# Cross-attention with residual, layer norm and a top-2 mixture-of-experts feed-forward

A Trainium2 kernel in Tile, and a series of changes to it. Each change is traced through the code, then its result is given.

The kernel runs cross-attention over four batches of 512 tokens, splitting matmul operands for TensorE into a rounded high part and a low remainder. A `fill` plan interleaves the next batch's preparation and the earlier units' layer norm and routing with the sixteen attention tiles. Routing builds a table of token numbers per expert and 128-row block; GpSimd gathers those rows from `scr` and adds the weighted results into `out` by accumulating DMA. The experts run as a software pipeline of `stage1`, `stage2` and `stage3` over jobs of two blocks, with weights in the tags `w0` and `w1`, hidden tiles in the ring `t2k`, and PSUM in the tags `A`, `B`, `C` and `R`. Four overflow blocks are unrolled and any further ones run in `For_i`; Tile's slots and generated semaphores order the engines.

## The inputs

The reference program's inputs, by name, type and shape:

~~~text
x: float32 [4, 512, 256]
ctx_768: float32 [4, 512, 192]
L0_xattn_Wq: float32 [256, 256]
L0_xattn_bq: float32 [256]
L0_xattn_Wk: float32 [192, 256]
L0_xattn_bk: float32 [256]
L0_xattn_Wv: float32 [192, 256]
L0_xattn_bv: float32 [256]
L0_ffn_Wr: float32 [8, 256]
L0_ffn_W1: float32 [8, 1024, 256]
L0_ffn_b1: float32 [8, 1024]
L0_ffn_W2: float32 [8, 256, 1024]
L0_ffn_b2: float32 [8, 256]
~~~

## The kernel

This version passes the check below.

~~~python
from contextlib import ExitStack
import numpy as np
import concourse.bass as bass
import concourse.tile as tile
from concourse import mybir
from concourse.bass import ds
from concourse.masks import make_identity
from concourse._compat import with_exitstack
F32 = mybir.dt.float32
F32R = mybir.dt.float32r
F16 = mybir.dt.float16
I32 = mybir.dt.int32
AF = mybir.ActivationFunctionType
ALU = mybir.AluOpType
AX = mybir.AxisListType
P = 128
NB, S, D, C = 4, 512, 256, 192
H = 256
E, M = 8, 1024
NTOK = NB * S
EPS = 1e-5
NOV = 4
MAXOV = 32
ROW = D + E
RSQRT_MAGIC = float(0x5F3759DF)
EARLY = (0, 1)
OROW_POOL = (0, 1)
OBLK_POOL = ()
NOH = 8
NRING = 15
HOT = 100
VL_POOL = False
TCKW = dict(schedule_with_timeline_sim=True)
@with_exitstack
def tile_xattn_moe(ctx: ExitStack, tc: tile.TileContext, x, ctx_t, w_q, w_v,
                   w1, b1, w2, b2, out):
    nc = tc.nc
    sync, act, dve, pool, pe = nc.sync, nc.scalar, nc.vector, nc.gpsimd, nc.tensor
    const = ctx.enter_context(tc.tile_pool(name="const", bufs=1))
    ring = ctx.enter_context(tc.tile_pool(name="ring", bufs=NRING))
    sm = ctx.enter_context(tc.tile_pool(name="sm", bufs=3))
    wraw = ctx.enter_context(tc.tile_pool(name="wraw", bufs=3))
    wsp = [ctx.enter_context(tc.tile_pool(name="wspa", bufs=8)), None]
    ffn = ctx.enter_context(tc.tile_pool(name="ffn", bufs=2))
    dram = ctx.enter_context(tc.tile_pool(name="dram", bufs=1, space=bass.MemoryType.DRAM))
    ps = ctx.enter_context(tc.tile_pool(name="ps", bufs=2, space=bass.MemoryType.PSUM))
    ps1 = ctx.enter_context(tc.tile_pool(name="ps1", bufs=1, space=bass.MemoryType.PSUM))
    attn = ExitStack()
    ab = attn.enter_context(tc.tile_pool(name="ab", bufs=2))
    ab1 = attn.enter_context(tc.tile_pool(name="ab1", bufs=1))
    def f32(ap):
        return ap.bitcast(F32)
    def mm_hl(o, pairs):
        n = len(pairs)
        for i, (l, r) in enumerate(pairs):
            pe.matmul(o, l, r, start=(i == 0), stop=(i == n - 1))
    def t2k(name, dt=F32R):
        return ring.tile([P, 512], dt, name=name, tag="t2k")
    xts, crs = {}, {}
    def load_x(b):
        xts[b] = ab.tile([P, 4, D], F32, name=f"xt{b}", tag="xt", bufs=4)
        for h in range(2) if b == 0 else (slice(0, 4),):
            ts_ = slice(2 * h, 2 * h + 2) if b == 0 else h
            sync.dma_start(xts[b][:, ts_, :], x[b, :, ts_, :])
    def load_c(b):
        cr = wraw.tile([P, 1024], F32, name=f"cr{b}", tag="raw")
        sync.dma_start(cr, ctx_t[b])
        crs[b] = cr
    load_x(0)
    wq_all = const.tile([P, 2 * D + 2 * (C + 1) + 2 + 2 * E], F32, name="wq_all")
    sync.dma_start(wq_all, w_q)
    o = 2 * D
    wq_sb = wq_all[:, 0:o].rearrange("p (k i) -> p k i", k=2)
    ka_sb = wq_all[:, o:o + 2 * (C + 1)].rearrange("p (k i) -> p k i", k=2)
    o += 2 * (C + 1)
    bq_sb = wq_all[:, o:o + 2]
    wr_sb = wq_all[:, o + 2:o + 2 + 2 * E].rearrange("p (k e) -> p k e", k=2)
    load_c(0)
    stv = wraw.tile([P, 1024], F32, name="stv", tag="raw")
    wv1, wv2, wvb = stv[:, 0:H], stv[:, H:2 * H], stv[:, 2 * H:3 * H]
    sync.dma_start(stv[:, 0:3 * H], w_v)
    for b in range(1, NB):
        load_x(b)
    b1_sb = const.tile([P, E, 8], F32, name="b1_sb")
    sync.dma_start(b1_sb, b1.rearrange("e p m -> p e m"))
    ident = const.tile([P, P], F32, name="ident")
    make_identity(nc, ident)
    iota_c = const.tile([P, P], F32, name="iota_c")
    pool.iota(iota_c, [[1, P]], base=0, channel_multiplier=0, allow_small_or_imprecise_dtypes=True)
    iota_p = const.tile([P, 1], F32, name="iota_p")
    pool.iota(iota_p, [[0, 1]], base=0, channel_multiplier=1, allow_small_or_imprecise_dtypes=True)
    tokid = const.tile([P, 16], F32, name="tokid")
    pool.iota(tokid, [[P, 16]], base=1, channel_multiplier=1, allow_small_or_imprecise_dtypes=True)
    bh = const.tile([P, 2, C + 1], F32R, name="bh")
    bl = const.tile([P, 2, C + 1], F32R, name="bl")
    tb = const.tile([P, 2], F32, name="tb")
    v1h = const.tile([P, H], F32R, name="v1h")
    v1l = const.tile([P, H], F32R, name="v1l")
    v4 = const.tile([P, H], F32R, name="v4")
    v5 = const.tile([P, H], F32R, name="v5")
    SC = 1.0 / 16.0
    def setup_b():
        for i in range(2):
            pb = ps.tile([P, 512], F32, name=f"pb{i}", tag="C")
            for k in range(2):
                pe.matmul(pb[:, 0:C + 1], wq_sb[:, k, i * P:(i + 1) * P], ka_sb[:, k, :],
                          start=(k == 0), stop=(k == 1))
            act.mul(bh[:, i, :], pb[:, 0:C + 1], SC)
            dve.scalar_tensor_tensor(bl[:, i, :], pb[:, 0:C + 1], SC, f32(bh[:, i, :]), op0=ALU.mult, op1=ALU.subtract)
        pbb = ps.tile([P, 512], F32, name="pbb", tag="C")
        for k in range(2):
            pe.matmul(pbb[:, 0:1], ka_sb[:, k, 0:P], bq_sb[:, k:k + 1], start=(k == 0), stop=(k == 1))
        for k in range(2):
            pe.matmul(pbb[0:65, 1:2], ka_sb[:, k, P:C + 1], bq_sb[:, k:k + 1], start=(k == 0), stop=(k == 1))
        dve.tensor_scalar(tb[:, 0:1], pbb[:, 0:1], SC, None, op0=ALU.mult)
        dve.tensor_scalar(tb[0:65, 1:2], pbb[0:65, 1:2], SC, None, op0=ALU.mult)
    def setup_v():
        act.copy(v1h, wv1)
        pool.tensor_tensor(v1l, wv1, f32(v1h), op=ALU.subtract)
        act.copy(v4, wv2)
        act.copy(v5[0:64], wv2[0:64])
        pool.tensor_tensor(v4[64:128], wv2[64:128], f32(v4[64:128]), op=ALU.subtract)
        pool.memset(f32(v5[64:128]), 0.0)
        act.copy(v5[64:65], wvb[64:65])
        wvh = stv[:, 3 * H:4 * H].bitcast(F32R)
        act.copy(wvh[96:97], wvb[96:97])
        pool.tensor_tensor(v5[96:97], wvb[96:97], f32(wvh[96:97]), op=ALU.subtract)
    c5s, q5s = [], []
    for i in range(2):
        q5 = const.tile([P, S], F32R, name=f"q5_{i}")
        pool.memset(f32(q5[64:128]), 0.0)
        q5s.append(q5)
        c5 = const.tile([P, S], F32R, name=f"c5_{i}")
        pool.memset(f32(c5[64:128]), 0.0)
        pool.memset(f32(c5[64:65]), 1.0)
        pool.memset(f32(c5[96:97]), 1.0)
        c5s.append(c5)
    def rstd_of(var, n):
        v = sm.tile([P, n], F32, name=f"rs_v{n}")
        dve.tensor_scalar(v, var, EPS, None, op0=ALU.add)
        it = sm.tile([P, n], I32, name=f"rs_i{n}")
        dve.tensor_scalar(it, v.bitcast(I32), 1, None, op0=ALU.logical_shift_right)
        y = sm.tile([P, n], F32, name=f"rs_y{n}")
        dve.tensor_scalar(y.bitcast(I32), it, -1.0, RSQRT_MAGIC, op0=ALU.mult, op1=ALU.add)
        for _ in range(3):
            t = sm.tile([P, n], F32, name=f"rs_t{n}")
            dve.scalar_tensor_tensor(t, v, -0.5, y, op0=ALU.mult, op1=ALU.mult)
            u = sm.tile([P, n], F32, name=f"rs_u{n}")
            dve.tensor_tensor(u, t, y, op=ALU.mult)
            y2 = sm.tile([P, n], F32, name=f"rs_y{n}")
            dve.scalar_tensor_tensor(y2, u, 1.5, y, op0=ALU.add, op1=ALU.mult)
            y = y2
        return y
    def ln_stats(mv, t, src):
        st = sm.tile([P, 6], F32, name="ln_st")
        dve.bn_stats(st, src)
        dve.bn_aggr(mv[:, t, :], st)
    def ln_scale(mv, n, pl, nm):
        r0 = rstd_of(mv[:, :, 1], n)
        r = pl.tile([P, n], F32, name=f"{nm}_r")
        dve.tensor_copy(r, r0)
        nmr = pl.tile([P, n], F32, name=f"{nm}_m")
        dve.scalar_tensor_tensor(nmr, mv[:, :, 0], -1.0, r, op0=ALU.mult, op1=ALU.mult)
        return r, nmr
    def ln_apply(eng, dst, src, r, nmr, i):
        if eng is act:
            act.activation(dst, src, AF.Identity, bias=nmr[:, i:i + 1], scale=r[:, i:i + 1])
        else:
            eng.tensor_scalar(dst, src, r[:, i:i + 1], nmr[:, i:i + 1], op0=ALU.mult, op1=ALU.add)
    ln1 = {}
    def ln1_stats(bs, nm):
        mv = const.tile([P, 4 * len(bs), 2], F32, name=f"ln1mv{nm}")
        for i, b in enumerate(bs):
            for t in range(4):
                ln_stats(mv, 4 * i + t, xts[b][:, t, :])
        r, nmr = ln_scale(mv, 4 * len(bs), const, f"ln1{nm}")
        for i, b in enumerate(bs):
            ln1[b] = (r, nmr, 4 * i)
    bt = {b: {} for b in range(NB)}
    def prep_norm(b):
        xn = ab1.tile([P, 4, D], F32, name="xn")
        r, nmr, o = ln1[b]
        for t in range(4):
            ln_apply(dve if b == 0 and t % 2 else act, xn[:, t, :], xts[b][:, t, :], r, nmr, o + t)
        bt[b]["xn"] = xn
    def prep_c(b):
        cr = crs[b]
        c1, c2 = cr[:, 0:S], cr[:, S:2 * S]
        c1h = ab.tile([P, S], F32R, name="c1h")
        c1l = ab.tile([P, S], F32R, name="c1l")
        c4 = ab.tile([P, S], F32R, name="c4")
        c5 = c5s[b % 2]
        act.copy(c1h, c1)
        pool.tensor_tensor(c1l, c1, f32(c1h), op=ALU.subtract)
        act.copy(c4, c2)
        pool.tensor_tensor(c5[0:64], c2[0:64], f32(c4[0:64]), op=ALU.subtract)
        bt[b]["c"] = (c1h, c1l, c4, c5)
    def prep_xT(b):
        xn = bt[b]["xn"]
        xh = ab1.tile([P, 2, S], F32R, name="xh")
        xl = ab1.tile([P, 2, S], F32R, name="xl")
        for k in range(2):
            pt = ps.tile([P, 512], F32, name="pt", tag="B")
            for t in range(4):
                pe.transpose(pt[:, t * P:(t + 1) * P], xn[:, t, k * P:(k + 1) * P], ident)
            act.copy(xh[:, k, :], pt)
            dve.tensor_tensor(xl[:, k, :], pt, f32(xh[:, k, :]), op=ALU.subtract)
        bt[b]["xT"] = (xh, xl)
    def prep_v(b, gs=(0, 1)):
        c1h, c1l, c4, c5 = bt[b]["c"]
        bt[b].setdefault("v", [])
        for g in gs:
            vh, vl = t2k("vh"), t2k("vl")
            pv = ps.tile([P, 512], F32, name="pv", tag="A", bufs=3)
            for j in range(2):
                kt = slice((2 * g + j) * P, (2 * g + j + 1) * P)
                mm_hl(pv[:, j * H:(j + 1) * H],
                      [(c1h[:, kt], v1h), (c1l[:, kt], v1h), (c1h[:, kt], v1l), (c4[:, kt], v4),
                       (c5[0:97, kt], v5[0:97])])
            act.copy(vh, pv)
            if VL_POOL:
                vf = ab.tile([P, S], F32, name="vf")
                act.copy(vf, pv)
                pool.tensor_tensor(vl, vf, f32(vh), op=ALU.subtract)
            else:
                dve.tensor_tensor(vl, pv, f32(vh), op=ALU.subtract)
            for j in range(2):
                bt[b]["v"].append((vh[:, j * H:(j + 1) * H], vl[:, j * H:(j + 1) * H]))
    def prep_qa(b):
        xh, xl = bt[b]["xT"]
        q1h, q1l = t2k("q1h"), t2k("q1l")
        prs = [(bh, xh), (bl, xh), (bh, xl)]
        pa = ps.tile([P, 512], F32, name="pa", tag="A", bufs=3)
        mm_hl(pa, [(l[:, k, 0:P], r[:, k, :]) for k in range(2) for l, r in prs])
        act.activation(q1h, pa, AF.Identity, bias=tb[:, 0:1])
        dve.scalar_tensor_tensor(q1l, pa, tb[:, 0:1], f32(q1h), op0=ALU.add, op1=ALU.subtract)
        bt[b]["q"] = (q1h, q1l)
    def prep_qc(b):
        xh, xl = bt[b]["xT"]
        prs = [(bh, xh), (bl, xh), (bh, xl)]
        q4, q5 = t2k("q4"), q5s[b % 2]
        pc = ps.tile([P, 512], F32, name="pc", tag="A", bufs=3)
        mm_hl(pc[0:65], [(l[:, k, P:C + 1], r[:, k, :]) for k in range(2) for l, r in prs])
        act.activation(q5[0:65], pc[0:65], AF.Identity, bias=tb[0:65, 1:2])
        dve.scalar_tensor_tensor(q4[64:128], pc[0:64], tb[0:64, 1:2], f32(q5[0:64]), op0=ALU.add, op1=ALU.subtract)
        act.activation(q4[0:64], pc[0:64], AF.Identity, bias=tb[0:64, 1:2])
        dve.scalar_tensor_tensor(q5[96:97], pc[64:65], tb[64:65, 1:2], f32(q5[64:65]), op0=ALU.add, op1=ALU.subtract)
        bt[b]["q"] += (q4, q5)
    at = {}
    units = [(b, 0, 4) for b in range(NB - 1)] + [(NB - 1, 0, 2), (NB - 1, 2, 2)]
    unit_of = {(u[0], t): u for u in units for t in range(u[1], u[1] + u[2])}
    un = {u: {} for u in units}
    def scores(b, t):
        q1h, q1l, q4, q5 = bt[b]["q"]
        c1h, c1l, c4, c5 = bt[b]["c"]
        q = slice(t * P, (t + 1) * P)
        pss = ps.tile([P, 512], F32, name="pss", tag="A", bufs=3)
        mm_hl(pss, [(q1h[:, q], c1h), (q1l[:, q], c1h), (q1h[:, q], c1l), (q4[:, q], c4),
                    (q5[0:97, q], c5[0:97])])
        nmx = sm.tile([P, 1], F32, name="nmx")
        dve.tensor_reduce(nmx, pss, AX.X, ALU.max, negate=True)
        pr = ab.tile([P, S], F32, name="pr", tag="pr", bufs=3)
        sume = sm.tile([P, 1], F32, name="sume")
        act.activation(pr, pss, AF.Exp, bias=nmx, accum_out=sume)
        rs = sm.tile([P, 1], F32, name="rs")
        dve.reciprocal(rs, sume)
        at[b, t] = (pr, rs)
    def attend_t(b, t):
        pr, rs = at.pop((b, t))
        pp = ps.tile([P, 512], F32, name="pp", tag="B")
        for k in range(4):
            pe.transpose(pp[:, k * P:(k + 1) * P], pr[:, k * P:(k + 1) * P], ident)
        ph = ab.tile([P, S], F32R, name="ph", tag="ph", bufs=3)
        pl = ab.tile([P, S], F32R, name="pl")
        act.copy(ph, pp)
        dve.tensor_tensor(pl, pp, f32(ph), op=ALU.subtract)
        at[b, t] = (ph, pl, rs)
    def attend_v(b, t):
        ph, pl, rs = at.pop((b, t))
        po = ps.tile([P, 512], F32, name="po", tag="C")
        prs = []
        for k in range(4):
            vh, vl = bt[b]["v"][k]
            z = slice(k * P, (k + 1) * P)
            prs += [(ph[:, z], vh), (pl[:, z], vh), (ph[:, z], vl)]
        mm_hl(po[:, 0:H], prs)
        xt = xts[b]
        dve.scalar_tensor_tensor(xt[:, t, :], po[:, 0:H], rs, xt[:, t, :], op0=ALU.mult, op1=ALU.add)
        u = unit_of[b, t]
        if "mv" not in un[u]:
            un[u]["mv"] = sm.tile([P, u[2], 2], F32, name=f"ln2_mv{u[2]}")
        ln_stats(un[u]["mv"], t - u[1], xt[:, t, :])
    base = const.tile([P, E], F32, name="base")
    dve.tensor_scalar(base, iota_c[:, 0:E], 2048.0, None, op0=ALU.mult)
    pad_p = const.tile([P, 1], F32, name="pad_p")
    dve.tensor_scalar(pad_p, iota_p, float(1 - P), None, op0=ALU.add)
    iota16 = const.tile([P, P], F16, name="iota16")
    dve.tensor_copy(iota16, iota_c)
    tri = const.tile([P, P], F16, name="tri")
    dve.tensor_scalar(tri, iota_c, iota_p, None, op0=ALU.is_gt)
    tri32 = const.tile([P, P], F32, name="tri32")
    dve.tensor_scalar(tri32, iota_c, iota_p, None, op0=ALU.is_gt)
    ones16 = const.tile([P, P], F16, name="ones16")
    pool.memset(ones16, 1.0)
    cst_p = const.tile([P, P], F32, name="cst_p")
    dve.tensor_scalar(cst_p, iota_c, 0.0, iota_p, op0=ALU.mult, op1=ALU.add)
    pr8 = ps1.tile([P, 512], F32, name="pr8", tag="R")
    tbl = pr8[:, 384:512]
    val = const.tile([P, P], F32, name="val")
    idx = const.tile([P, P], I32, name="idx")
    idxA = const.tile([P, 16], I32, name="idxA")
    scr = dram.tile([P + NTOK, ROW], F32, name="scr")
    def zero_rows():
        zero = wraw.tile([P, 1024], F32, name="zero", tag="raw")[:, 0:ROW]
        pool.memset(zero, 0.0)
        sync.dma_start(scr[0:P, :], zero)
        sync.dma_start(out[0:P, :], zero[:, 0:D])
    def post_norm(u, eng):
        b, t0, n = u
        xt = xts[b]
        r0 = P + b * S + t0 * P
        sync.dma_start(out[r0:r0 + n * P, :].rearrange("(t p) d -> p t d", p=P), xt[:, t0:t0 + n, :])
        r, nmr = ln_scale(un[u]["mv"], n, sm, f"ln2_{n}")
        xr = ab1.tile([P, n, D], F32, name=f"xr{n}", tag="xr", bufs=2)
        for t in range(n):
            ln_apply(eng, xr[:, t, :], xt[:, t0 + t, :], r, nmr, t)
        sync.dma_start(scr[r0:r0 + n * P, 0:D].rearrange("(t p) d -> p t d", p=P), xr)
        un[u]["xr"] = xr
    def post_router(u):
        b, t0, n = u
        xr = un[u]["xr"]
        x2T = [ab.tile([P, n * P], F32, name=f"x2T{k}", tag="ph", bufs=3) for k in range(2)]
        for k in range(2):
            pt2 = ps.tile([P, 512], F32, name="pt2", tag="B")
            for t in range(n):
                pe.transpose(pt2[:, t * P:(t + 1) * P], xr[:, t, k * P:(k + 1) * P], ident)
            act.copy(x2T[k], pt2[:, 0:n * P])
        un[u]["x2T"] = x2T
    def post_logits(u):
        b, t0, n = u
        x2T = un[u]["x2T"]
        for t in range(n):
            g = 4 * b + t0 + t
            for k in range(2):
                pe.matmul(pr8[:, g * E:(g + 1) * E], x2T[k][:, t * P:(t + 1) * P], wr_sb[:, k, :],
                          start=(k == 0), stop=(k == 1))
    def to_index(dst, v, n):
        z = sm.tile([P, n], F32, name=f"ix_z{n}", bufs=1)
        dve.tensor_scalar(z, v, 0.0, pad_p, op0=ALU.is_equal, op1=ALU.mult)
        z2 = sm.tile([P, n], F32, name=f"ix_w{n}", bufs=1)
        dve.tensor_tensor(z2, z, v, op=ALU.add)
        dve.tensor_scalar(dst, z2, float(P - 1), None, op0=ALU.add)
    rt, oht = {}, {}
    def route_top(u):
        nt, g0 = u[2], 4 * u[0] + u[1]
        lg = pr8[:, g0 * E:(g0 + nt) * E].rearrange("p (t e) -> p t e", e=E)
        def bc(ap):
            return ap.unsqueeze(2).to_broadcast([P, nt, E])
        def t3(name, dt=F32):
            return sm.tile([P, nt, E], dt, name=f"{name}_{nt}", bufs=1)
        def t2(name):
            return sm.tile([P, nt], F32, name=f"{name}_{nt}", bufs=1)
        v8, i8 = t3("v8"), sm.tile([P, nt, E], mybir.dt.uint32, name=f"i8_{nt}", bufs=1)
        for t in range(nt):
            dve.max(v8[:, t, :], lg[:, t, :])
            dve.max_index(i8[:, t, :], v8[:, t, :], lg[:, t, :])
        oh = sm.tile([P, nt, 2, E], F32, name=f"oh_{nt}", bufs=1)
        for j in range(2):
            dve.tensor_tensor(oh[:, :, j, :], iota_c[:, 0:E].unsqueeze(1).to_broadcast([P, nt, E]),
                              i8[:, :, j:j + 1].to_broadcast([P, nt, E]), op=ALU.is_equal)
        msk = t3("msk", F16)
        dve.tensor_tensor(msk, oh[:, :, 0, :], oh[:, :, 1, :], op=ALU.add)
        rt[u] = (oh, msk, v8, t3, t2, bc)
    def route_weights(u):
        nt, g0 = u[2], 4 * u[0] + u[1]
        oh, msk, v8, t3, t2, bc = rt[u]
        d = t3("d")
        dve.tensor_tensor(d, v8, v8[:, :, 0:1].to_broadcast([P, nt, E]), op=ALU.subtract)
        ex = t3("ex")
        act.activation(ex, d, AF.Exp)
        se = t2("se")
        dve.tensor_reduce(se, ex, AX.X, ALU.add)
        rse = t2("rse")
        dve.reciprocal(rse, se)
        pk = sm.tile([P, nt, 2], F32, name=f"pk_{nt}", bufs=1)
        dve.tensor_tensor(pk, ex[:, :, 0:2], rse.unsqueeze(2).to_broadcast([P, nt, 2]), op=ALU.mult)
        den = t2("den")
        dve.tensor_tensor(den, pk[:, :, 0], pk[:, :, 1], op=ALU.add)
        rden = t2("rden")
        dve.reciprocal(rden, den)
        a1, a2 = t3("d"), t3("ex")
        for j, a in enumerate((a1, a2)):
            g = t2(f"g{j}")
            dve.tensor_tensor(g, pk[:, :, j], rden, op=ALU.mult)
            dve.tensor_tensor(a, oh[:, :, j, :], bc(g), op=ALU.mult)
        wt = t3("wt")
        dve.tensor_tensor(wt, a1, a2, op=ALU.add)
        r0 = P + g0 * P
        sync.dma_start(scr[r0:r0 + nt * P, D:ROW].rearrange("(t p) d -> p t d", p=P), wt)
    def route_rank(u):
        nt, msk = u[2], rt[u][1]
        mf = msk.rearrange("p t e -> p (t e)")
        rk = pr8[:, 128:128 + nt * E]
        for j in range(nt):
            pe.matmul(rk[:, j * E:nt * E], ones16 if j else tri, mf[:, 0:(nt - j) * E],
                      start=(j == 0), stop=(j == nt - 1))
        cn = pr8[:, 256:256 + E]
        for j in range(nt):
            pe.matmul(cn, ones16, mf[:, j * E:(j + 1) * E], start=(j == 0), stop=(j == nt - 1))
    def route_slots(u):
        nt, g0 = u[2], 4 * u[0] + u[1]
        oh, msk, _, t3, _, _ = rt[u]
        rk, cn = pr8[:, 128:128 + nt * E], pr8[:, 256:256 + E]
        sl = t3("sl")
        dve.tensor_tensor(sl, rk.rearrange("p (t e) -> p t e", e=E), base.unsqueeze(1).to_broadcast([P, nt, E]), op=ALU.add)
        so = sm.tile([P, nt, 2, E], F32, name=f"so_{nt}", bufs=1)
        dve.tensor_tensor(so, oh, sl.unsqueeze(2).to_broadcast([P, nt, 2, E]), op=ALU.mult)
        s2 = sm.tile([P, nt, 2], F32, name=f"s2_{nt}", bufs=1)
        dve.tensor_reduce(s2, so, AX.X, ALU.add)
        si = sm.tile([P, 2 * nt], I32, name=f"si_{nt}", bufs=1)
        dve.tensor_copy(si, s2.rearrange("p t a -> p (t a)"))
        ri = sm.tile([P, 2 * nt], I32, name=f"ri_{nt}", bufs=1)
        dve.tensor_scalar(ri, si, 127, None, op0=ALU.bitwise_and)
        bi = sm.tile([P, 2 * nt], I32, name=f"bi_{nt}", bufs=1)
        dve.tensor_scalar(bi, si, 7, None, op0=ALU.logical_shift_right)
        rf = sm.tile([P, 2 * nt], F32, name=f"rf_{nt}", bufs=1)
        dve.tensor_copy(rf, ri)
        bf = sm.tile([P, 2 * nt], F32, name=f"bf_{nt}", bufs=1)
        dve.tensor_copy(bf, bi)
        dve.tensor_tensor(base, cn, base, op=ALU.add)
        if u == units[NB - 2]:
            for e in EARLY:
                dve.tensor_scalar(base[:, e:e + 1], base[:, e:e + 1], 2048.0 * e + 256.0, None, op0=ALU.max)
        ohs = []
        for t in range(nt):
            for j in range(2):
                c, g = 2 * t + j, g0 + t
                orow = sm.tile([P, P], F16, name="orow", bufs=NOH)
                (pool if u[0] in OROW_POOL else dve).tensor_scalar(orow, iota16, rf[:, c:c + 1], None, op0=ALU.is_equal)
                oblk = sm.tile([P, P], F16, name="oblk", bufs=NOH)
                (pool if u[0] in OBLK_POOL else dve).tensor_scalar(oblk, iota16, bf[:, c:c + 1], tokid[:, g:g + 1],
                                                                   op0=ALU.is_equal, op1=ALU.mult)
                ohs.append((orow, oblk))
        oht[u] = ohs
    def route_table(u):
        ohs = oht[u]
        mm_hl(tbl, ohs)
        if u == units[0]:
            dve.tensor_copy(val, tbl)
        else:
            dve.tensor_tensor(val, tbl, val, op=ALU.add)
        if u == units[NB - 2]:
            iA = idxA.rearrange("p (e j) -> p e j", j=2)
            for i, e in enumerate(EARLY):
                to_index(iA[:, i, :], val[:, 16 * e:16 * e + 2], 2)
        if u == units[-1]:
            to_index(idx, val, P)
    w1v = w1.rearrange("e p k m -> e p (k m)")
    w2v = w2.rearrange("e p k m -> e p (k m)")
    def wtile(name, i, dt=F32R):
        return wsp[i].tile([P, 1024], dt, name=name, tag=f"w{i}", bufs=8)
    def weights(e, lo=dve):
        o = []
        for n in range(4):
            r = wraw.tile([P, 1024], F32, name=f"wr{n}", tag="raw")
            src = (w1v, w2v)[n // 2]
            sync.dma_start(r, src[e, :, (n % 2) * 1024:(n % 2 + 1) * 1024])
            h, l = wtile(f"wh{n}", e % 2), wtile(f"wl{n}", e % 2)
            for i in range(2):
                z = slice(i * 512, (i + 1) * 512)
                act.copy(h[:, z], r[:, z])
                lo.tensor_tensor(l[:, z], r[:, z], f32(h[:, z]), op=ALU.subtract)
            o.append((h, l))
        return o
    def gather(ixs, rows=NTOK):
        xgs = []
        for j, ix in enumerate(ixs):
            xg = ffn.tile([P, ROW], F32, name=f"xg{j}", tag="xg", bufs=6)
            pool.indirect_dma_start(xg[:], None, scr[0:P + rows, :], bass.IndirectOffsetOnAxis(ap=ix, axis=0))
            xgs.append(xg)
        return xgs
    def fetch(e, ixs, b2b, rows=NTOK):
        return dict(e=e, ixs=ixs, b2b=b2b, xgs=gather(ixs, rows))
    def stage1(jb):
        jb["ws"] = ws[jb["e"]]
        px = ps.tile([P, 2, 256], F32, name="px", tag="B")
        for j, xg in enumerate(jb["xgs"]):
            for k in range(2):
                pe.transpose(px[:, k, j * P:(j + 1) * P], xg[:, k * P:(k + 1) * P], ident)
        gh = ffn.tile([P, 2, 256], F32R, name="gxh")
        gl = ffn.tile([P, 2, 256], F32R, name="gxl")
        act.copy(gh, px)
        dve.tensor_tensor(gl, px, f32(gh), op=ALU.subtract)
        jb.update(gh=gh, gl=gl, wcols=[])
        for xg in jb["xgs"]:
            wc = sm.tile([P, 1], F32, name="wc", bufs=6)
            pool.tensor_copy(wc, xg[:, D + jb["e"]:D + jb["e"] + 1])
            jb["wcols"].append(wc)
    def stage2(jb, gs=(0, 1, 2, 3)):
        e, xh, xl = jb["e"], jb["gh"], jb["gl"]
        jb.setdefault("h", [])
        for g in gs:
            phh = ps.tile([P, 2, 256], F32, name="phh", tag="A", bufs=3)
            for i in range(2):
                m = slice((2 * g + i) * P, (2 * g + i + 1) * P)
                mm_hl(phh[:, i, :], [(w[:, m], r[:, k, :]) for k in range(2)
                                     for w, r in ((jb["ws"][k][0], xh), (jb["ws"][k][1], xh), (jb["ws"][k][0], xl))])
            gg = ffn.tile([P, 2, 256], F32, name="gg")
            for i in range(2):
                act.activation(gg[:, i, :], phh[:, i, :], AF.Gelu, bias=b1_sb[:, e, 2 * g + i:2 * g + i + 1])
            hh = t2k("hh").rearrange("p (a b) -> p a b", a=2)
            hl = t2k("hl").rearrange("p (a b) -> p a b", a=2)
            dve.tensor_copy(hh, gg)
            dve.tensor_tensor(hl, gg, f32(hh), op=ALU.subtract)
            jb["h"].append((hh, hl))
    def finish(py, ix, wcol, b2b):
        y = ffn.tile([P, H], F32, name="y", bufs=3)
        dve.tensor_tensor(y, py, b2b, op=ALU.add)
        yw = y
        dve.tensor_scalar(yw, y, wcol, None, op0=ALU.mult)
        pool.indirect_dma_start(out[:], bass.IndirectOffsetOnAxis(ap=ix, axis=0), yw[:], None, compute_op=ALU.add)
    def stage3(jb, js=(0, 1)):
        for j in js:
            t = slice(j * P, (j + 1) * P)
            py = ps.tile([P, 512], F32, name="py", tag="C")
            prs = []
            for m in range(8):
                (hh, hl), (wh, wl) = jb["h"][m // 2], jb["ws"][2 + m // 4]
                r = slice((m % 4) * H, (m % 4 + 1) * H)
                prs += [(hh[:, m % 2, t], wh[:, r]), (hl[:, m % 2, t], wh[:, r]), (hh[:, m % 2, t], wl[:, r])]
            mm_hl(py[:, 0:H], prs)
            finish(py[:, 0:H], jb["ixs"][j], jb["wcols"][j], jb["b2b"])
    def load_b2(src):
        b2b = ffn.tile([P, H], F32, name="b2b", bufs=2)
        sync.dma_start(b2b, src.to_broadcast([P, H]))
        return b2b
    def ov_list():
        pv = ps1.tile([P, 512], F32, name="pv_t", tag="R")
        pe.transpose(pv[:, 0:P], val, ident)
        vT = const.tile([P, P], F32, name="vT")
        dve.tensor_copy(vT, pv[:, 0:P])
        ci = const.tile([P, 1], I32, name="ov_ci")
        dve.tensor_copy(ci, iota_p)
        cj = const.tile([P, 1], I32, name="ov_cj")
        dve.tensor_scalar(cj, ci, 15, None, op0=ALU.bitwise_and)
        cf = const.tile([P, 1], F32, name="ov_cf")
        dve.tensor_copy(cf, cj)
        ge = const.tile([P, 1], F32, name="ov_ge")
        dve.tensor_scalar(ge, cf, 3.5, None, op0=ALU.is_gt)
        vd = const.tile([P, 1], F32, name="ov_vd")
        dve.scalar_tensor_tensor(vd, vT[:, 0:1], 0.0, ge, op0=ALU.is_gt, op1=ALU.mult)
        pe.matmul(pv[:, 128:129], tri32, vd, start=True, stop=True)
        pos = const.tile([P, 1], F32, name="ov_pos")
        dve.tensor_copy(pos, pv[:, 128:129])
        oh = const.tile([P, MAXOV], F32, name="ov_oh")
        dve.tensor_scalar(oh, iota_c[:, 0:MAXOV], pos, vd, op0=ALU.is_equal, op1=ALU.mult)
        pe.matmul(pv[:, 160:160 + MAXOV], vT, oh, start=True, stop=True)
        pe.matmul(pv[:, 200:200 + MAXOV], cst_p, oh, start=True, stop=True)
        ones32 = const.tile([P, P], F32, name="ov_ones")
        dve.memset(ones32, 1.0)
        pe.matmul(pv[:, 240:241], ones32, vd, start=True, stop=True)
        vo = const.tile([P, MAXOV], F32, name="ov_val")
        dve.tensor_copy(vo, pv[:, 160:160 + MAXOV])
        ixo = const.tile([P, MAXOV], I32, name="ov_ix")
        to_index(ixo, vo, MAXOV)
        ec = const.tile([P, MAXOV + 1], I32, name="ov_ec")
        dve.tensor_copy(ec[:, 0:MAXOV], pv[:, 200:200 + MAXOV])
        dve.tensor_copy(ec[:, MAXOV:MAXOV + 1], pv[:, 240:241])
        ee = const.tile([P, MAXOV], I32, name="ov_ee")
        dve.tensor_scalar(ee, ec[:, 0:MAXOV], 4, None, op0=ALU.logical_shift_right)
        ef = const.tile([P, MAXOV], F32, name="ov_ef")
        dve.tensor_copy(ef, ee)
        return ixo, ee, ef, ec
    def ov_load(ix, ereg, efc, i):
        wp = []
        for n in range(4):
            r = wtile(f"ow{n}", i, F32)
            src = (w1v, w2v)[n // 2]
            sync.dma_start(r, src[ds(ereg, 1), :, (n % 2) * 1024:(n % 2 + 1) * 1024].rearrange("o p f -> p (o f)"))
            wp.append(r)
        b1t = ffn.tile([P, 8], F32, name="ov_b1", bufs=NOV)
        sync.dma_start(b1t, b1[ds(ereg, 1)].rearrange("o p m -> p (o m)"))
        return dict(ix=ix, wp=wp, b1t=b1t, b2b=load_b2(b2[ds(ereg, 1), :]), efc=efc)
    def ov_1(jb):
        (xg,) = gather([jb["ix"]])
        px = ps.tile([P, 2, P], F32, name="px", tag="B")
        for k in range(2):
            pe.transpose(px[:, k, :], xg[:, k * P:(k + 1) * P], ident)
        xT = ffn.tile([P, 2, P], F32, name="ov_xT")
        act.copy(xT, px)
        wc8 = ffn.tile([P, E], F32, name="ov_w8")
        dve.scalar_tensor_tensor(wc8, iota_c[:, 0:E], jb["efc"], xg[:, D:ROW], op0=ALU.is_equal, op1=ALU.mult)
        wcol = ffn.tile([P, 1], F32, name="ov_wc", bufs=NOV)
        dve.tensor_reduce(wcol, wc8, AX.X, ALU.add)
        jb.update(xT=xT, wcol=wcol)
    def ov_2(jb):
        wp, xT, b1t = jb["wp"], jb["xT"], jb["b1t"]
        gg = [t2k(f"ov_g{g}", F32).rearrange("p (a b) -> p a b", a=4) for g in range(2)]
        for g in range(2):
            ph = ps.tile([P, 4, P], F32, name="ph_o", tag="A", bufs=3)
            for i in range(4):
                m = slice((4 * g + i) * P, (4 * g + i + 1) * P)
                mm_hl(ph[:, i, :], [(wp[k][:, m], xT[:, k, :]) for k in range(2)])
            for i in range(4):
                act.activation(gg[g][:, i, :], ph[:, i, :], AF.Gelu, bias=b1t[:, 4 * g + i:4 * g + i + 1])
        jb["g"] = gg
    def ov_3(jb):
        gg, wp = jb["g"], jb["wp"]
        py = ps.tile([P, 512], F32, name="py", tag="C")
        mm_hl(py[:, 0:H], [(gg[m // 4][:, m % 4, :], wp[2 + m // 4][:, (m % 4) * H:(m % 4 + 1) * H]) for m in range(8)])
        finish(py[:, 0:H], jb["ix"], jb["wcol"], jb["b2b"])
    ws, b2s = {}, {}
    def take(e, h):
        c = e * 16 + 2 * h
        return fetch(e, [idx[:, c:c + 1], idx[:, c + 1:c + 2]], b2s[e])
    def hot(f, *a):
        with tc.high_priority(offset=HOT):
            f(*a)
    tiles = [(b, t) for b in range(NB) for t in range(4)]
    ln1_stats([0], "a")
    setup_b()
    prep_c(0)
    setup_v()
    prep_norm(0)
    prep_v(0, (0,))
    prep_xT(0)
    prep_qa(0)
    prep_qc(0)
    load_c(1)
    ln1_stats([1], "b")
    prep_v(0, (1,))
    scores(0, 0)
    scores(0, 1)
    prep_norm(1)
    prep_c(1)
    prep_xT(1)
    ln1_stats([2, 3], "c")
    zero_rows()
    fill = {(b, t, i): [] for b in range(NB) for t in range(4) for i in (0, 1, 2)}
    def plan(b, t, i, f, *a):
        fill[b, t, i].append((f, a))
    for b in range(NB - 1):
        n, u = b + 1, units[b]
        plan(b, 0, 1, prep_qa, n)
        plan(b, 1, 1, prep_qc, n)
        plan(b, 2, 1, prep_v, n, (0,))
        plan(b, 3, 2, prep_v, n, (1,))
        if b + 2 < NB:
            plan(b, 2, 0, load_c, b + 2)
            plan(b, 2, 0, prep_norm, b + 2)
            plan(b, 3, 1, prep_c, b + 2)
            plan(b, 3, 1, prep_xT, b + 2)
        plan(n, 0, 0, post_norm, u, pool)
        if n < NB - 1:
            plan(n, 1, 2, post_router, u)
            plan(n, 2, 2, post_logits, u)
            plan(n, 2, 2, route_top, u)
            plan(n, 3, 2, route_weights, u)
            plan(n + 1, 0, 1, route_rank, u)
            plan(n + 1, 0, 1, route_slots, u)
            plan(n + 1, 2, 1, route_table, u)
    def w0():
        b2s[0] = load_b2(b2[0:1, :])
        ws[0] = weights(0, pool)
    plan(2, 1, 0, w0)
    u = units[NB - 2]
    plan(3, 0, 2, post_router, u)
    plan(3, 1, 1, post_logits, u)
    plan(3, 1, 2, hot, route_top, u)
    plan(3, 2, 2, route_weights, u)
    plan(3, 2, 2, hot, route_rank, u)
    plan(3, 2, 2, hot, route_slots, u)
    plan(3, 2, 0, post_norm, units[-2], act)
    plan(3, 3, 1, post_router, units[-2])
    plan(3, 3, 2, hot, route_table, u)
    for b in range(NB):
        for t in range(4):
            g = 4 * b + t
            for f, a in fill[b, t, 0]:
                f(*a)
            hot(attend_t, b, t)
            if g + 2 < 16:
                hot(scores, *tiles[g + 2])
            for f, a in fill[b, t, 1]:
                f(*a)
            hot(attend_v, b, t)
            for f, a in fill[b, t, 2]:
                f(*a)
    ua, ub = units[-2:]
    j0 = fetch(0, [idxA[:, 0:1], idxA[:, 1:2]], b2s[0], rows=(NB - 1) * S)
    b2s[1] = load_b2(b2[1:2, :])
    j1 = fetch(1, [idxA[:, 2:3], idxA[:, 3:4]], b2s[1], rows=(NB - 1) * S)
    post_norm(ub, act)
    post_logits(ua)
    route_top(ua)
    route_rank(ua)
    route_slots(ua)
    route_weights(ua)
    post_router(ub)
    post_logits(ub)
    attn.close()
    wsp[1] = ctx.enter_context(tc.tile_pool(name="wspb", bufs=8))
    hot(route_top, ub)
    stage1(j0)
    stage2(j0, (0, 1))
    ws[1] = weights(1)
    route_table(ua)
    hot(route_rank, ub)
    hot(route_slots, ub)
    hot(route_weights, ub)
    stage2(j0, (2, 3))
    stage1(j1)
    hot(route_table, ub)
    stage2(j1)
    stage3(j0)
    order = [(0, 1), (1, 1)] + [(e, h) for e in range(2, E) for h in range(2)]
    fetched = []
    def fetch_next():
        if order:
            e, h = order.pop(0)
            if e not in b2s:
                b2s[e] = load_b2(b2[e:e + 1, :])
            fetched.append(take(e, h))
            fetched[-1]["h_"] = h
    for _ in range(3):
        fetch_next()
    ixo, ee, ef, ec = ov_list()
    spe = [mybir.EngineType.SP]
    why = "an expert's number, below 8 by construction"
    regs = [nc.values_load(ee[0:1, j:j + 1], engines=spe, min_val=0, max_val=E - 1,
                           skip_runtime_bounds_check_because=why) for j in range(NOV)]
    ovs = []
    def ov_next(i):
        j = len(ovs)
        ovs.append(ov_load(ixo[:, j:j + 1], regs[j], ef[:, j:j + 1], i))
    prev = j1
    cur = fetched.pop(0)
    stage1(cur)
    while cur is not None:
        fetch_next()
        e, h = cur["e"], cur["h_"]
        if e == 1 or (h == 1 and 1 < e < E - 1):
            ws[e + 1] = weights(e + 1)
        if e == E - 1:
            ov_next(0)
        new = fetched.pop(0) if fetched else None
        stage2(cur)
        if new is not None:
            stage1(new)
        else:
            ov_1(ovs[0])
        stage3(prev)
        prev, cur = cur, new
    ov_2(ovs[0])
    stage3(prev)
    for j in range(NOV):
        if j + 2 < NOV:
            ov_next(1)
        if j + 1 < NOV:
            ov_1(ovs[j + 1])
            ov_2(ovs[j + 1])
        ov_3(ovs[j])
    n_ov = nc.values_load(ec[0:1, MAXOV:MAXOV + 1], min_val=0, max_val=MAXOV,
                          skip_runtime_bounds_check_because="at most 32 blocks by construction")
    with tc.For_i(NOV, n_ov, 1) as i:
        ixc = ffn.tile([P, 1], I32, name="lp_ix")
        dve.tensor_copy(ixc, ixo[:, ds(i, 1)])
        efc = ffn.tile([P, 1], F32, name="lp_ef")
        dve.tensor_copy(efc, ef[:, ds(i, 1)])
        ereg = nc.values_load(ee[0:1, ds(i, 1)], engines=spe, min_val=0, max_val=E - 1,
                              skip_runtime_bounds_check_because=why)
        jb = ov_load(ixc[:, 0:1], ereg, efc, 0)
        ov_1(jb)
        ov_2(jb)
        ov_3(jb)
def _layouts(i):
    f = lambda n: np.asarray(i[n])
    rows = lambda a: a.reshape(2, P, -1).transpose(1, 0, 2).reshape(P, -1)
    ka = np.concatenate([f("L0_xattn_Wk"), f("L0_xattn_bk")[None]], 0)
    wv, ct = f("L0_xattn_Wv"), f("ctx_768").transpose(0, 2, 1)
    bv = np.zeros((P, H), np.float32)
    bv[64] = bv[96] = f("L0_xattn_bv")
    return {
        "x": f("x").reshape(NB, 4, P, D).transpose(0, 2, 1, 3),
        "ctx_t": np.concatenate([ct[:, :P], np.concatenate([ct[:, P:], ct[:, P:]], 1)], 2),
        "w_q": np.concatenate([rows(f("L0_xattn_Wq").T), rows(ka.T), rows(f("L0_xattn_bq")), rows(f("L0_ffn_Wr").T)], 1),
        "w_v": np.concatenate([wv[:P], np.concatenate([wv[P:], wv[P:]], 0), bv], 1),
        "w1": f("L0_ffn_W1").transpose(0, 2, 1).reshape(E, 2, P, M).transpose(0, 2, 1, 3),
        "b1": f("L0_ffn_b1").reshape(E, 8, P).transpose(0, 2, 1),
        "w2": f("L0_ffn_W2").transpose(0, 2, 1).reshape(E, 8, P, H).transpose(0, 2, 1, 3),
        "b2": f("L0_ffn_b2"),
    }
def kernel(**inputs):
    import concourse.bacc as bacc
    from concourse.bass_utils import run_bass_kernel_spmd
    nc = bacc.Bacc("TRN2", target_bir_lowering=False, num_devices=1)
    arrays, aps = {}, {}
    for name, a in _layouts(inputs).items():
        a = np.ascontiguousarray(a)
        arrays[f"in_{name}"] = a
        aps[name] = nc.dram_tensor(f"in_{name}", a.shape, mybir.dt.from_np(a.dtype), kind="ExternalInput").ap()
    o = nc.dram_tensor("out_0", (NTOK + P, D), F32, kind="ExternalOutput").ap()
    with tile.TileContext(nc, **TCKW) as tc:
        tile_xattn_moe(tc, out=o, **aps)
    r = run_bass_kernel_spmd(nc, [arrays], core_ids=[0])
    return r.results[0]["out_0"][P:].reshape(NB, S, D)
~~~

## The check

Each version is built for the chip and then run in the instruction-level simulator with its race detector on. The run must end, and the outputs must be finite and agree with the reference within bounds. A version can fail by a data race (a PSUM bank conflict among them), a semaphore race, a deadlock, NaN or inf, wrong values, a read of memory that it has not written, or a refusal by the build. The simulator fills memory that was never written with NaN and refuses most reads of bytes that still belong to an earlier tile. Tile gives a tile its slot at its first write; tiles of one tag take their slots in the order in which the code first writes them, while other ready work may be reordered; a deadlock over slots is found when the kernel is built.

## Change 1, to the kernel above

~~~diff
--- before.py
+++ after.py
@@ -30,7 +30,6 @@
 NRING = 15
 HOT = 100
 VL_POOL = False
-TCKW = dict(schedule_with_timeline_sim=True)
 @with_exitstack
 def tile_xattn_moe(ctx: ExitStack, tc: tile.TileContext, x, ctx_t, w_q, w_v,
                    w1, b1, w2, b2, out):
@@ -616,6 +615,8 @@
     def hot(f, *a):
         with tc.high_priority(offset=HOT):
             f(*a)
+    man = tc.manual_schedule(engines={mybir.EngineType.PE})
+    man.__enter__()
     tiles = [(b, t) for b in range(NB) for t in range(4)]
     ln1_stats([0], "a")
     setup_b()
@@ -760,6 +761,7 @@
             ov_1(ovs[j + 1])
             ov_2(ovs[j + 1])
         ov_3(ovs[j])
+    man.__exit__(None, None, None)
     n_ov = nc.values_load(ec[0:1, MAXOV:MAXOV + 1], min_val=0, max_val=MAXOV,
                           skip_runtime_bounds_check_because="at most 32 blocks by construction")
     with tc.For_i(NOV, n_ov, 1) as i:
@@ -800,7 +802,7 @@
         arrays[f"in_{name}"] = a
         aps[name] = nc.dram_tensor(f"in_{name}", a.shape, mybir.dt.from_np(a.dtype), kind="ExternalInput").ap()
     o = nc.dram_tensor("out_0", (NTOK + P, D), F32, kind="ExternalOutput").ap()
-    with tile.TileContext(nc, **TCKW) as tc:
+    with tile.TileContext(nc) as tc:
         tile_xattn_moe(tc, out=o, **aps)
     r = run_bass_kernel_spmd(nc, [arrays], core_ids=[0])
     return r.results[0]["out_0"][P:].reshape(NB, S, D)
~~~

The scheduler option `TCKW` is dropped, and a `manual_schedule` over PE spans the body from `ln1_stats([0], "a")` to the last static `ov_3`. Two things are to be checked: whether PE in written order can always get its `A`, `B`, `C` and `t2k` slots without waiting on its own later work, and whether `man.__exit__` closes the manual region cleanly ahead of `n_ov` and `For_i`.

The PSUM tags have 3 slots for `A`, 2 for `B`, 2 for `C` and 1 for `R`. ACT and DVE empty them: a `phh` by two `AF.Gelu` calls, a `pss` by `dve.tensor_reduce` and `AF.Exp`, a `py` by `dve.tensor_tensor(y, py, b2b, op=ALU.add)`. `AF.Exp` needs one of 3 `pr` slots, and `scores` for tile g+2 follows `attend_t` for g, so two are live.

In `t2k`, attention holds 7 tiles per batch and 14 over two, below `NRING = 15`. Each job's `stage2` adds 8 to the 8 that the previous job's `stage3` has yet to read. The sixteenth, the last `hl`, waits for that `stage3`, and PE first reads it one `stage3` later. The two `x2T` of a unit and one `ph` fit the 3 slots of tag `ph`. In `w0`, half of `weights(2)` waits for `stage3` of `(0, 1)`, and the `load_b2` for expert 2 waits for its `finish`; PE reads `ws[2]` only after that `stage3`, and ACT and SP, whose order is not fixed, can run the Gelus of `(1, 1)` and the `wr` loads ahead of what waits. No PE wait points at later PE work.

`man.__enter__()` and `man.__exit__(None, None, None)` stand at the same level of the function. Each `hot` closes its priority before returning. `n_ov` and `tc.For_i(NOV, n_ov, 1)` follow the exit, so the loop lies wholly outside the region.

Verdict: it passes the check.

Result: the version passed the check.

## Change 2, on top of change 1

~~~diff
--- before.py
+++ after.py
@@ -30,6 +30,7 @@
 NRING = 15
 HOT = 100
 VL_POOL = False
+TCKW = dict(schedule_with_timeline_sim=True)
 @with_exitstack
 def tile_xattn_moe(ctx: ExitStack, tc: tile.TileContext, x, ctx_t, w_q, w_v,
                    w1, b1, w2, b2, out):
@@ -615,7 +616,7 @@
     def hot(f, *a):
         with tc.high_priority(offset=HOT):
             f(*a)
-    man = tc.manual_schedule(engines={mybir.EngineType.PE})
+    man = tc.manual_schedule(engines={mybir.EngineType.PE,mybir.EngineType.SP,mybir.EngineType.DVE,mybir.EngineType.Activation,mybir.EngineType.Pool})
     man.__enter__()
     tiles = [(b, t) for b in range(NB) for t in range(4)]
     ln1_stats([0], "a")
@@ -806,3 +807,4 @@
         tile_xattn_moe(tc, out=o, **aps)
     r = run_bass_kernel_spmd(nc, [arrays], core_ids=[0])
     return r.results[0]["out_0"][P:].reshape(NB, S, D)
+TCKW=dict(schedule_with_timeline_sim=True)
~~~

The manual schedule is widened from PE to all five engines, and `TCKW` is bound twice at module level while the call stays `TileContext(nc)`. Two things are to be checked: whether `w0` slots for `weights(2)` come free when PE and Activation both keep written order through `stage2` and `stage3`, and whether the build succeeds under the scheduling mode that `TileContext(nc)` selects without `TCKW`.

`wspa` gives `w0` 8 slots, all held by `ws[0]`. Job `(0, 1)` last reads the first four tiles in `stage2` and the other four in `stage3`. That `stage3` is written in the iteration of `(1, 1)`, after `weights(2)` and `stage2(cur)`. On Activation the Gelus of `(1, 1)` follow the copies of `weights(2)`, so the copy into `wh2` would wait for PE work that waits for those Gelus.

Activation halts before that copy. On SP the `load_b2` for expert 2, from the third `fetch_next()`, needs a third `b2b` beside `b2s[0]` and `b2s[1]`, with `bufs=2`. `b2s[0]` is freed only by `finish` in `stage3` of `(0, 1)`. Behind that load sit the `wr` loads, so the first copy lacks data, no Gelu of `(1, 1)` runs, three `phh` keep `A`, and the fourth keeps PE from reaching that `stage3`.

`tile.TileContext(nc)` reads neither `TCKW` binding. The five engines' orders are fixed as written, which leaves the default mode no order that breaks the circle.

Verdict: it deadlocks.

Result: the version deadlocked.

~~~text
DeadlockException: Deadlock detected!
Tile b2b_2388 (needed by I-2389, InstDMACopy from kernel.py::535) is waiting for a slot of tag 'b2b' (without tag= or offset=, a tile's tag is its name) of pool 'ffn' (bufs=2); all of that tag's slots are held by b2b_1177, b2b_1865.
Tile phh_2727 (needed by I-2728, InstMatmult from kernel.py::56) is waiting for a slot of tag 'A' of pool 'ps' (bufs=3); all of that tag's slots are held by phh_2667, phh_2687, phh_2707.
If the tiles on a line above must be live at the same time, raise bufs= for their tag or give some of them another tag.
  line 806, in kernel: with tile.TileContext(nc) as tc:
~~~

## Change 3, on top of change 1

~~~diff
--- before.py
+++ after.py
@@ -30,6 +30,7 @@
 NRING = 15
 HOT = 100
 VL_POOL = False
+TCKW = dict(schedule_with_timeline_sim=True)
 @with_exitstack
 def tile_xattn_moe(ctx: ExitStack, tc: tile.TileContext, x, ctx_t, w_q, w_v,
                    w1, b1, w2, b2, out):
@@ -802,7 +803,7 @@
         arrays[f"in_{name}"] = a
         aps[name] = nc.dram_tensor(f"in_{name}", a.shape, mybir.dt.from_np(a.dtype), kind="ExternalInput").ap()
     o = nc.dram_tensor("out_0", (NTOK + P, D), F32, kind="ExternalOutput").ap()
-    with tile.TileContext(nc) as tc:
+    with tile.TileContext(nc, **TCKW) as tc:
         tile_xattn_moe(tc, out=o, **aps)
     r = run_bass_kernel_spmd(nc, [arrays], core_ids=[0])
     return r.results[0]["out_0"][P:].reshape(NB, S, D)
~~~

`TCKW` is defined again and passed to `TileContext`, so `schedule_with_timeline_sim=True` applies together with the manual schedule over PE. Two things are to be checked: whether the timeline scheduler accepts the fixed PE order alongside the `hot` priorities, and whether its ordering of the other engines frees the `w0`, `t2k` and PSUM slots that PE needs next.

`hot` wraps a call in `tc.high_priority(offset=HOT)`, a rank among ready work, while PE keeps the written order. At each hot call the inputs are already written: `scores` for `(n, 0)` comes in the pass of `(b, 2)`, after `prep_qa` at `(b, 0)` and `prep_qc` at `(b, 1)`. `attend_v` for `(n, 0)` comes after both `prep_v` calls, at `(b, 2)` and `(b, 3)`. The fixed PE order therefore respects every data dependence, whatever the rank.

`ws[0]` fills the 8 `w0` slots; four come free with `stage2` of `(0, 1)`, the other four with its `stage3`, written after `weights(2)` and `stage2` of `(1, 1)`. Activation is free, so the Gelus of `(1, 1)` run while the copies wait, and its four `phh` pass through 3 `A` slots. PE then reaches that `stage3`, and reads `ws[2]` only in the next iteration. SP is free too, so the `wr` loads pass the `load_b2` that waits for the same `stage3`. Of 16 open `t2k` tiles 15 fit; the last `hl` follows `stage3(prev)`, and PE reads it one `stage3` later. Both `py` tiles fit the 2 `C` slots.

Verdict: it passes the check.

Result: the version passed the check.
